# A change to a kernel

A Trainium2 kernel in raw Bass. Each change is traced through the code before it is run; then its result is given, and at the end why.

## The inputs

From the reference program:

~~~python
kernel_name = 'mk_seq_postln_d1_jaxref_r4_f3a9bd'
_drawn_inputs = setup_inputs
def setup_inputs(seed: int=0):
    np.random.seed(seed)
    _w = jnp.asarray
    def _L0_attn_setup():
        import jax, jax.numpy as jnp
        import numpy as np
        B, L, D = (2, 512, 256)
        H = 16
        DH = D // H
        def rope_tables(seq_len, dim):
            inv_freq = 1.0 / 10000.0 ** (jnp.arange(0, dim, 2, dtype=jnp.float32) / dim)
            t = jnp.arange(seq_len, dtype=jnp.float32)
            freqs = jnp.outer(t, inv_freq)
            emb = jnp.concatenate([freqs, freqs], -1)
            return (jnp.cos(emb), jnp.sin(emb))
        def rotate_half(x):
            x1, x2 = (x[..., :x.shape[-1] // 2], x[..., x.shape[-1] // 2:])
            return jnp.concatenate([-x2, x1], axis=-1)
        key = jax.random.key(seed)
        k1, k2, k3 = jax.random.split(key, 3)
        x = jax.random.normal(k1, (B, L, D), dtype=jnp.float32)
        Wqkv = jax.random.normal(k2, (D, 3 * D), dtype=jnp.float32) / np.sqrt(D)
        Wo = jax.random.normal(k3, (D, D), dtype=jnp.float32) / np.sqrt(D)
        return {'x': x, 'Wqkv': Wqkv, 'Wo': Wo}
    _L0_attn_in = _L0_attn_setup()
    def _L0_ffn_setup():
        import jax, jax.numpy as jnp
        import numpy as np
        D, H, O, E, TOPK = (256, 1024, 256, 8, 2)
        B, S = (4, 256)
        key = jax.random.key(seed)
        ks = jax.random.split(key, 12)
        std = 0.02
        return {'hidden_states': jax.random.normal(ks[0], (B, S, D), dtype=jnp.float32), 'norm_weight': jnp.ones((D,), dtype=jnp.float32), 'router_w': jax.random.normal(ks[1], (E, D), dtype=jnp.float32) * std, 'sw1': jax.random.normal(ks[2], (D, H), dtype=jnp.float32) * (1.0 / np.sqrt(D)), 'sb1': jnp.zeros((H,), dtype=jnp.float32), 'sw2': jax.random.normal(ks[3], (H, O), dtype=jnp.float32) * (1.0 / np.sqrt(H)), 'sb2': jnp.zeros((O,), dtype=jnp.float32), 'ew1': jax.random.normal(ks[4], (E, D, H), dtype=jnp.float32) * (1.0 / np.sqrt(D)), 'eb1': jnp.zeros((E, H), dtype=jnp.float32), 'ew2': jax.random.normal(ks[5], (E, H, O), dtype=jnp.float32) * (1.0 / np.sqrt(H)), 'eb2': jnp.zeros((E, O), dtype=jnp.float32)}
    _L0_ffn_in = _L0_ffn_setup()
    _d = {'L0_attn_x': _L0_attn_in['x'], 'L0_attn_Wqkv': _L0_attn_in['Wqkv'], 'L0_attn_Wo': _L0_attn_in['Wo'], 'L0_ffn_norm_weight': _L0_ffn_in['norm_weight'], 'L0_ffn_router_w': _L0_ffn_in['router_w'], 'L0_ffn_sw1': _L0_ffn_in['sw1'], 'L0_ffn_sb1': _L0_ffn_in['sb1'], 'L0_ffn_sw2': _L0_ffn_in['sw2'], 'L0_ffn_sb2': _L0_ffn_in['sb2'], 'L0_ffn_ew1': _L0_ffn_in['ew1'], 'L0_ffn_eb1': _L0_ffn_in['eb1'], 'L0_ffn_ew2': _L0_ffn_in['ew2'], 'L0_ffn_eb2': _L0_ffn_in['eb2']}
    _x0 = _d['L0_attn_x']
    _d['L0_attn_x'] = jax.random.normal(jax.random.fold_in(jax.random.key(seed), 1), (8, 512, 256), dtype=_x0.dtype)
    del _x0
    return _d
def setup_inputs(seed=0):
    import zlib
    import numpy as np
    out = dict(_drawn_inputs(seed))
    spreads = {'L0_ffn_norm_weight': (1.0, 0.2),
     'L0_ffn_sb1': (0.0, 0.1),
     'L0_ffn_sb2': (0.0, 0.1),
     'L0_ffn_eb1': (0.0, 0.1),
     'L0_ffn_eb2': (0.0, 0.1)}
    factors = {}
    for name, (base, spread) in spreads.items():
        noise = np.random.default_rng([zlib.crc32(name.encode()), seed]).standard_normal(out[name].shape)
        drawn = base * np.exp(spread * noise) if base else spread * noise
        out[name] = jnp.asarray(drawn.astype(out[name].dtype))
    for name, factor in factors.items():
        out[name] = (out[name] * factor).astype(out[name].dtype)
    return out
~~~

## The kernel

This version passes the check below. Parts that the changes do not touch are left out, as marked.

~~~python
from contextlib import ExitStack
import concourse.bass as bass
from concourse import mybir
import numpy as np
F32 = mybir.dt.float32
F32R = mybir.dt.float32r
BF16 = mybir.dt.bfloat16
U32 = mybir.dt.uint32
I32 = mybir.dt.int32
ALU = mybir.AluOpType
ACT = mybir.ActivationFunctionType
AX_X = mybir.AxisListType.X
P = 128
class Steps:
    def __init__(self, nc, ctx, tag):
        self.nc, self.ctx, self.tag = nc, ctx, tag
    def sb(self, name, shape, dt):
        return self.ctx.enter_context(self.nc.sbuf_tensor(f"{self.tag}_{name}", shape, dt))
    def ps(self, name, shape, dt):
        return self.ctx.enter_context(self.nc.psum_tensor(f"{self.tag}_{name}", shape, dt))
    def sem(self, name):
        return self.ctx.enter_context(self.nc.semaphore(f"{self.tag}_{name}"))
HEAD_DIM = 16
def attention(nc, xT, Wqkv, rope_cos, rope_sin, attn_out, slots_x, norm):
    D, T = xT.shape
    L = rope_cos.shape[1]
    DH = HEAD_DIM
    H = D // DH
    B = T // L
    NT = L // P
    DC = D // P
    G = 4
    HG = H // G
    U = G * NT
    NG = B * HG
    PAIRS = P // (2 * DH)
    HALF = P // 2
    KQ = 3 * DH
    KM = KQ + 2
    NB = 2 * D // P
    BLOCKS = B * NB
    SLOTS = 4
    BOUNCE = 4
    SCALE = float(DH) ** -0.5
    A_LEAD = U + 13
    BODY = 2 * HG
    FIRST = 1
# ... lines 48 to 57 stand in the diff
    Q_PIECES, K_PIECES = (0, 1, 0), (0, 0, 1)
    with ExitStack() as ctx:
        a = Steps(nc, ctx, "att")
        WN = Wqkv.shape[1]
        cos = a.sb("cos", [P, L], F32)
        sin = a.sb("sin", [P, L], F32)
        xt = a.sb("xt", [P, 2, DC, L], F32)
        wh = a.sb("wh", [P, DC, WN], F32R)
        wl = a.sb("wl", [P, DC, WN], F32R)
        xh = a.sb("xh", [P, 2, DC, L], F32R)
        xl = a.sb("xl", [P, 2, DC, L], F32R)
        zero = norm.acc[:, 0:8, :].rearrange("p t d -> p (t d)")
        identf = a.sb("identf", [P, P], F32)
        rc = a.sb("rc", [P, L], F32)
        rs = a.sb("rs", [P, L], F32)
        rr = a.sb("rr", [P, L], F32)
        hl = a.sb("hl", [P, 2, 2, L], F32R)
        qs = a.sb("qs", [P, SLOTS, PAIRS, L], F32R)
        ks = a.sb("ks", [P, SLOTS, PAIRS, L], F32R)
        V = a.sb("V", [P, 2, NT, H, 32], F32)
        prob = a.sb("prob", [P, PR, L], F32)
        mx = a.sb("mx", [P, 2, U], F32)
        mm = a.sb("mm", [P, P], F32)
        mrow = a.sb("mrow", [2 * U, P], F32R)
        oT = a.sb("oT", [P, L], F32)
# ... lines 83 to 95 stand in the diff
        s_wh, s_wl = a.sem("w_hi"), a.sem("w_lo")
        s_xh, s_xl = a.sem("x_hi"), a.sem("x_lo")
        s_ones = a.sem("ones_set")
        s_init = a.sem("init")
        s_zero = a.sem("slots_zeroed")
        s_amm = a.sem("score_rows")
        s_max = a.sem("row_max")
        s_bmm = a.sem("score_cols")
        s_exp = a.sem("probs")
# ... lines 105 to 107 left out
        s_onrm = a.sem("o_normed")
        s_ost = [a.sem(f"o_stored{i}") for i in range(2)]
        s_msp = a.sem("max_split")
        s_mtr = a.sem("max_turned")
        s_mev = a.sem("max_copied")
        s_mout = a.sem("max_bounced")
        s_min = a.sem("max_ready")
        s_cmm, s_rmm = a.sem("plain_projected"), a.sem("rotated_projected")
        s_cev, s_rev = a.sem("plain_copied"), a.sem("rotated_copied")
        s_rc, s_rs = a.sem("cos_part"), a.sem("sin_part")
        s_hi, s_lo = a.sem("qk_hi"), a.sem("qk_lo")
        s_out = [a.sem(f"qk_bounced{i}") for i in range(2)]
        s_stk = [a.sem(f"{n}_stacked") for n in "qk"]
        s_vmm = a.sem("v_projected")
        s_vev = a.sem("v_ready")
# ... lines 123 to 125 left out
        def wait(eng, it, s, v, per_group):
            if it is None and v <= 0:
                return
            assert v > 0, (v, s)
            eng.wait_ge(s, at(it, v, per_group))
        def groups(eng, period, after_loop=None):
            for p in range(-QK_LEAD, HEAD):
                period(p, None)
            with eng.Fori(0, PASSES) as it:
                for p in range(HEAD, HEAD + BODY):
                    period(p, it)
            if after_loop is not None:
                after_loop()
            for p in range(TAIL, NG + 1):
                period(p, None)
        def valid(i, n):
            return 0 <= i < n
        def slot_of(g):
            return (g // 2) % SLOTS
        def rows_of(half, n):
            return slice(half * HALF, half * HALF + n)
        block = ctx.enter_context(nc.Block())
        @block.sync
        def _(sp):
            x_seq = xT.rearrange("(c p) (b l) -> b p c l", p=P, l=L)
            out_seq = attn_out.rearrange("(b t p) d -> b p t d", t=NT, p=P)
            slots = slots_x.rearrange("(p r) d -> p (r d)", p=P)
            pieces = list(range(0, slots.shape[1], zero.shape[1]))
            def load_x(b):
# ... lines 155 to 177 stand in the diff
                sp.wait_ge(s_mout, 16 * (g + 1))
                if g >= 1:
                    sp.wait_ge(s_min, 32 * g)
                for half in range(2):
                    src = max_rows[g % BOUNCE, half * U:(half + 1) * U].rearrange("(m j t) q -> m j (t q)", m=2, t=NT)
                    dst = qs[half * HALF + KQ:half * HALF + KM, slot_of(g), 2 * (g % 2):2 * (g % 2) + 2, :]
                    sp.dma_start(dst.bitcast(F32), src).then_inc(s_min, 16)
            def store_out(b):
                sp.wait_ge(s_onrm, HG * (b + 1))
# ... lines 187 to 192 left out
            for p in range(-QK_LEAD, NG + 1):
                if valid(p + QK_LEAD - 1, BLOCKS):
                    stack_block(p + QK_LEAD - 1)
                if p % 4 == 2 and 2 <= (p + 6) // 4 + 2 < B:
                    b = (p + 6) // 4
                    sp.wait_ge(s_xl, b + 1)
                    load_x(b + 2)
                if p % 4 == 1 and 0 <= (p - 5) // 4 < B:
                    store_out((p - 5) // 4)
                if valid(p + 1, NG):
                    place_max(p + 1)
# ... lines 204 to 210 stand in the diff
            assert len(pieces) <= 2 * (NG - TAIL)
            sp.wait_ge(s_zero, 16 * len(pieces))
            for b in range(B - 1):
                if b >= B - 3:
                    sp.wait_ge(s_ost[b % 2], 16 * (b // 2 + 1))
                norm.load_attention(sp, attn_out, b)
            store_out(B - 1)
            for k in range(2):
                sp.wait_ge(s_ost[k], 16 * (B // 2))
        @block.gpsimd
        def _(pool):
            for k, step in enumerate((
# ... lines 223 to 229 stand in the diff
            )):
                step().then_inc(s_init, 1)
                pool.wait_ge(s_init, k + 1)
            pool.wait_ge(s_tab, 32)
            def x_lo(b, it):
                v = b + 1
                pool.wait_ge(s_xh, v if it is None else v + it * 2)
                pool.tensor_tensor(xl[:, b % 2], xt[:, b % 2], xh[:, b % 2].bitcast(F32), ALU.subtract).then_inc(s_xl, 1)
            def period(p, it):
# ... lines 239 to 244 stand in the diff
                wait(pool, it, s_rev, i + 1, 1)
                pool.tensor_tensor(rs[:, :], rs[:, :], sin[:, :], ALU.mult).then_inc(s_rs, 1)
# ... lines 247 to 263 stand in the diff
            def score_rows(n, it):
                g, m = n // U, n % U
# ... lines 266 to 325 stand in the diff
                if kt == 0:
                    wait(pe, it, s_oev, g, 1)
                    if hg == 0:
                        wait(pe, it, s_vev, NT * (b + 1), 1)
                n = g * U + kt * G
                wait(pe, it, s_exp, n + G, U)
                for j in range(G):
                    m = pe.matmul(psV[32 * j:32 * j + 32, :], V[:, b % 2, kt, hg * G + j, :], prob[:, (n + j) % PR, :],
                                  start=(kt == 0), stop=(kt == NT - 1))
                m.then_inc(s_pv, 1)
            def period(p, it):
                for u in range(U):
# ... lines 338 to 342 left out
                    if u % 2 == 0 and valid(n + A_LEAD, NG * U):
                        score_rows(n + A_LEAD, it)
                    if u % G == ADD_PV and valid(n - ADD_PV - G, NG * U):
                        add_pv((n - ADD_PV - G) // U, ((n - ADD_PV - G) % U) // G, it)
                    if u in PROJECT_QK and valid(p + QK_LEAD, BLOCKS):
                        project_qk(p + QK_LEAD, PROJECT_QK.index(u), it)
                    if u == TURN_MAX and valid(p + 1, NG):
                        turn_max(p + 1, it)
                    if u == TURN_OUT and valid(p - 1, NG):
# ... lines 352 to 359 stand in the diff
            def exps(n, it):
# ... lines 361 to 371 stand in the diff
            def copy_v(tile, it):
                b, t = tile // NT, tile % NT
                wait(act, it, s_vmm, tile + 1, 1)
# ... lines 375 to 382 stand in the diff
                wait(act, it, s_vmm, NT * (b - 1), 1)
                act.activation(xh[:, b % 2], xt[:, b % 2], ACT.Copy).then_inc(s_xh, 1)
            act.wait_ge(s_w, 16)
            act.activation(wh[:, :, :], w, ACT.Copy).then_inc(s_wh, 1)
            x_hi(0, None)
            def period(p, it):
                for u in range(U):
                    n = p * U + u
# ... lines 391 to 402 left out
        def _(dve):
# ... lines 404 to 407 left out
                done[0] += 1
            def linked(it):
                wait(dve, it, s_dve, done[0], LINKS)
            def row_max(n, it):
# ... lines 412 to 435 stand in the diff
                else:
                    linked(it)
                    if hg == 0:
                        v = 16 * (b // 2)
                        if it is not None:
                            dve.wait_ge(s_ost[b % 2], v + it * 16)
                        elif v > 0:
                            dve.wait_ge(s_ost[b % 2], v)
                    dve.tensor_tensor(ob[:, b % 2, :, hg * G * DH:(hg + 1) * G * DH].rearrange("p t (j d) -> p t j d", d=DH),
# ... lines 445 to 456 stand in the diff
                    if valid(n + A_LEAD, NG * U):
                        row_max(n + A_LEAD, it)
                    if u == SPLIT_MAX and valid(p + 1, NG):
                        split_max(p + 1, it)
                    if u == COPY_MAX and valid(p + 1, NG):
                        copy_max(p + 1, it)
                    if u in NORM_OUT and valid(p - 1, NG):
                        norm_out(p - 1, NORM_OUT.index(u), it)
# ... lines 465 to 468 left out
class NormInputs:
    def __init__(self, nc, ctx, T, L, D):
        a = Steps(nc, ctx, "pre")
        self.acc = a.sb("acc", [P, T // P, D], F32)
        self.s_at = [a.sem(f"attention_loaded{b}") for b in range(T // L)]
        self.NT = L // P
    def load_attention(self, sp, attn, b):
        src = attn.rearrange("(b t p) d -> b p t d", t=self.NT, p=P)
        sp.dma_start(self.acc[:, b * self.NT:(b + 1) * self.NT, :], src[b]).then_inc(self.s_at[b], 16)
def norm_and_route(nc, x, attn, Wo, norm_w, router_wT, sw1, sb1c, sw2, sb2, rows, given, m):
    T, D = attn.shape
    DC, NT = D // P, given.NT
    E = router_wT.shape[1]
    NB = T // (NT * P)
    TILES = NB * NT
    SWP = DC * sw1.shape[1] // 512
    SPLIT_FROM = 6
    with ExitStack() as ctx:
# ... lines 487 to 504 left out
        s_wo, s_w = a.sem("projection_weights"), a.sem("weights")
# ... lines 506 to 528 left out
        def _(sp):
# ... lines 530 to 535 left out
            for b in range(NB):
                if b >= 2:
                    sp.wait_ge(s_y, NT * (b - 1))
                if b >= 1:
                    sp.dma_start(xr[:, b % 2], x_blk[b]).then_inc(s_xr[b % 2], 16)
                if b == 1:
                    for w, src in ((sw[0], sw1), (sw[1], sw2)):
                        n = src.shape[1]
                        sp.dma_start(w[:, :, :].rearrange("p a b -> p (a b)").rearrange("p (c n) -> p c n", n=n),
                                     src.rearrange("(c p) n -> p c n", p=P)).then_inc(s_sw, 16)
# ... lines 546 to 548 left out
        def _(pool):
# ... lines 550 to 555 left out
            )):
                step().then_inc(s_id, 1)
# ... lines 558 to 560 left out
            for i in range(TILES):
                pool.wait_ge(s_x1, i + 1)
                pool.tensor_tensor(rows[:, i, :], m.acc[:, i, :], nw[:, :], ALU.mult).then_inc(s_xw, 1)
# ... lines 564 to 568 left out
            pool.wait_ge(s_xw, TILES)
            pool.wait_ge(s_swl, 2 * SWP)
        SLOTS = TILES + 8
# ... lines 572 to 619 left out
        def _(act):
            act.wait_ge(s_id, 4)
            for slot in range(SLOTS):
                turn, dev, rms, scale, norm, route = stages(slot, (0, 2, 3, 5, 6, 7))
                if turn is not None:
# ... lines 625 to 628 left out
                    act.activation(aT[:, i % 2, :], psT[i % 2][:, 0:D], ACT.Copy).then_inc(s_tcp, 1)
# ... lines 630 to 641 left out
                if scale is not None:
# ... lines 643 to 645 left out
                    act.activation(rows[:, i, :], rows[:, i, :], ACT.Identity, scale=sd[:, i % 4, 3:4]).then_inc(s_row, 1)
                if norm is not None:
                    i = norm
                    act.wait_ge(s_ntr, i + 1)
                    act.activation(m.rowsT[:, :, i * P:(i + 1) * P], psN[i % 2][:, 0:D].rearrange("p (c q) -> p c q", c=DC),
                                   ACT.Copy).then_inc(s_ncp, 1)
                if route is not None:
                    i = route
                    act.wait_ge(s_log, i + 1)
                    act.activation(m.logits[:, i, :], psL[i % 2][:, 0:E], ACT.Copy).then_inc(s_lcp, 1)
# ... lines 656 to 686 left out
class Nth:
    def __init__(self, k, it=None, base=0):
        self.k, self.it, self.base = k, it, base
# ... lines 690 to 693 left out
    def next(self):
        return Nth(self.k + 1, self.it)
    def before(self):
        return Nth(self.k - 1, self.it)
    def wait(self, eng, s, per, off):
        v = per * self.k + off
        if self.it is None:
            if v > 0:
                eng.wait_ge(s, v)
        else:
            assert v + 2 * per > 0
            eng.wait_ge(s, v + self.it * (2 * per))
class Shared:
    def __init__(self, a, m, first, buffers=1):
        self.m, self.first, self.buffers = m, first, buffers
        self.DC, self.D = m.rowsT.shape[1], m.acc.shape[2]
        self.HC = m.sb1.shape[1]
        self.BL = 2 * P
        self.xh = a.sb("xh", [P, 2, self.DC, self.BL], F32R)
        self.xl = a.sb("xl", [P, 2, self.DC, self.BL], F32R)
        self.h32 = a.sb("h32", [P, 4, self.BL], F32)
        self.hh = [a.sb(f"hh{i}", [P, self.HC, self.BL], F32R) for i in range(buffers)]
        self.hl = [a.sb(f"hl{i}", [P, self.HC, self.BL], F32R) for i in range(buffers)]
# ... lines 717 to 727 left out
    def rows_of(self, n):
        return self.m.rowsT[:, :, bass.ds(n.n * self.BL + self.first * P, self.BL)]
    def rows_hi(self, act, n):
        n.wait(act, self.up_done, self.HC, -self.HC)
        act.activation(self.xh[:, n.parity], self.rows_of(n), ACT.Copy).then_inc(self.rows_hi_ready, 1)
# ... lines 733 to 736 left out
    def up(self, pe, n, first=0, last=None):
        hi, lo, x = self.m.sw1_hi, self.m.sw1_lo, n.parity
        n.wait(pe, self.rows_lo_ready, 1, 1)
        for h in range(first, last or self.HC):
            n.wait(pe, self.relu_done, self.HC, h - 3)
            ps, cols = self.psU[h % 4][:, 0:self.BL], slice(h * P, (h + 1) * P)
# ... lines 743 to 747 left out
    def relu(self, act, n, h, rounded=True):
        n.wait(act, self.up_done, self.HC, h + 1)
        n.wait(act, self.lo_ready, self.HC, h - 3)
        src = self.psU[h % 4][:, 0:self.BL]
# ... lines 752 to 759 left out
    def hidden_lo(self, eng, n, h):
        n.wait(eng, self.relu_done, self.HC, h + 1)
        hh, hl = self.hidden_of(n)
        eng.tensor_tensor(hl[:, h, :], self.h32[:, h % 4, :], hh[:, h, :].bitcast(F32),
                          ALU.subtract).then_inc(self.lo_ready, 1)
    def down(self, pe, n, part=0, parts=1):
        hi, lo = self.m.sw2_hi, self.m.sw2_lo
        hh, hl = self.hidden_of(n)
# ... lines 768 to 770 left out
        for step in range(part * steps, (part + 1) * steps):
# ... lines 772 to 774 left out
            ps, rows = self.psD[n.parity][:, r, :], slice(r * P, (r + 1) * P)
# ... lines 776 to 784 left out
def shared_and_dispatch(nc, tri, marks, slots_x, rows, weights, m):
    TILES, E = m.logits.shape[1], m.logits.shape[2]
    NB = m.early_blocks
    RANK_AFTER = 1
    POOLED = 2
    LT = m.list_tile
    NL = m.tile_expert.shape[1]
    MOST = TILES * P // LT
    with ExitStack() as ctx:
# ... lines 794 to 800 left out
        both = a.sb("both", [P, TILES, E], F32)
        top = a.sb("top", [P, 2, TILES], F32)
        kt = a.sb("kt", [P, TILES], F32)
# ... lines 804 to 815 left out
        psR = a.ps("psR", [P, 512], F32)
        psC = a.ps("psC", [P, 512], F32)
        s_k = a.sem("constants")
        s_sig = a.sem("probabilities")
        s_both = a.sem("experts_marked")
        s_rank = a.sem("ranks")
# ... lines 822 to 828 stand in the diff
        idx = mk[:, E + MOST:E + MOST + NL]
        first = mk[:, E + MOST + NL:E + MOST + NL + TILES]
        assert marks.shape[1] == E + MOST + NL + TILES
        block = ctx.enter_context(nc.Block())
        @block.sync
# ... lines 834 to 847 left out
        def _(pe):
            def do(n):
                shared.up(pe, n)
                if n.is_number(RANK_AFTER):
# ... lines 852 to 855 left out
                    pe.matmul(psC[:, 0:TILES * E], ones[:, :], flat, start=True, stop=True).then_inc(s_rank, 1)
# ... lines 857 to 869 left out
        def _(dve):
# ... lines 871 to 898 left out
            def place():
# ... lines 900 to 916 left out
                dve.tensor_copy(m.slot[:, :, :], spot[:, :, :]).then_inc(s_slot, 1)
# ... lines 918 to 949 left out
            dve.wait_ge(s_bias, 2 * (NB - 2))
            shared.add(dve, Nth(NB - 1))
        @block.gpsimd
        def _(pool):
            for n in range(POOLED):
                for h in range(shared.HC):
                    shared.hidden_lo(pool, Nth(n), h)
# ... lines 957 to 965 stand in the diff
        E, D, HID = ew1.shape
        self.last = E - 1
        self.w1 = [a.sb("w1_0", [P, D // P, HID], F32)]
        self.w2 = [a.sb("w2_0", [P, HID // P, D], F32)]
# ... lines 970 to 979 left out
    def load_w1(self, sp, k, e):
        src = self.sources[0]
        sp.dma_start(self.w1[k][:, :, :], src[bass.ds(e, 1)].rearrange("o (c p) h -> p (o c) h", p=P)).then_inc(self.s_w1[k], 16)
    def load_b1(self, sp, k, e):
        sp.dma_start(self.b1[:, k, :], self.sources[1][bass.ds(e, 1)].rearrange("o p h -> p (o h)")).then_inc(self.s_b1[k], 16)
    def load_w2(self, sp, k, e):
        src = self.sources[2]
        sp.dma_start(self.w2[k][:, :, :], src[bass.ds(e, 1)].rearrange("o (c p) d -> p (o c) d", p=P)).then_inc(self.s_w2[k], 16)
# ... lines 988 to 993 left out
def experts(nc, slots_x, weights, slots_y, m):
    w1, w2, b1, b2 = weights.w1, weights.w2, weights.b1, weights.b2
    s_w1, s_w2, s_b1, s_b2 = weights.s_w1, weights.s_w2, weights.s_b1, weights.s_b2
    D, HID = slots_x.shape[1], w1[0].shape[2]
    DC, HC = D // P, HID // P
    LT = m.list_tile
    NL = m.tile_expert.shape[1]
# ... lines 1001 to 1003 left out
    with ExitStack() as ctx:
# ... lines 1005 to 1012 left out
        xh = a.sb("xh", [P, 2, DC, LT], F32R)
        xl = a.sb("xl", [P, 2, DC, LT], F32R)
        hh = a.sb("hh", [P, HC, LT], F32R)
        hl = a.sb("hl", [P, HC, LT], F32R)
# ... lines 1017 to 1047 left out
            def wait(self, eng, s, per_tile, off):
                v = per_tile * self.n + off
                if self.it is None:
                    if v > 0:
                        eng.wait_ge(s, v)
                else:
                    assert v > 0
                    eng.wait_ge(s, v + self.it * (2 * per_tile))
# ... lines 1056 to 1065 left out
        def _(sp):
# ... lines 1067 to 1070 left out
            def step(t):
# ... lines 1072 to 1126 left out
        def _(pe):
# ... lines 1128 to 1135 left out
            def down(t, h):
# ... lines 1137 to 1141 left out
                for r in range(RT):
                    ps, rows = psD[t.k][:, r, :], slice(r * P, (r + 1) * P)
# ... lines 1144 to 1148 left out
            def up(t, h):
# ... lines 1150 to 1155 left out
                ps, cols = psU[h // 2][:, h % 2, :], slice(h * P, (h + 1) * P)
# ... lines 1157 to 1161 left out
            def period(t):
# ... lines 1163 to 1173 left out
        def _(act):
            def rows_hi(t):
                t.wait(act, s_tr, 1, 1)
                t.wait(act, s_up, HC, -HC)
                act.activation(xh[:, t.k], psT[:, :, :], ACT.Copy).then_inc(s_xh, 1)
            def w1_hi(t, q):
# ... lines 1180 to 1182 left out
                act.activation(w1_piece(w1h, q), w1_piece(w1[t.k], q), ACT.Copy).then_inc(s_w1h, 1)
            def w2_hi(t, q):
# ... lines 1185 to 1187 left out
                act.activation(w2_piece(w2h, q), w2_piece(w2[t.k], q), ACT.Copy).then_inc(s_w2h, 1)
# ... lines 1189 to 1195 left out
            def period(t):
# ... lines 1197 to 1211 left out
        def _(dve):
            def rows_lo(t):
                t.wait(dve, s_xh, 1, 1)
                dve.tensor_tensor(xl[:, t.k], psT[:, :, :], xh[:, t.k].bitcast(F32), ALU.subtract).then_inc(s_xl, 1)
# ... lines 1216 to 1232 left out
            def period(t):
# ... lines 1234 to 1252 left out
def combine(nc, slots_y, out, m):
    T, D = out.shape
    TILES = T // P
    R, RG = 8, 8
    NB = TILES // 2 - m.early_blocks
    with ExitStack() as ctx:
# ... lines 1259 to 1267 left out
        s_g = [a.sem(f"gathered{i}") for i in range(RG)]
# ... lines 1269 to 1275 left out
        s_dve = a.sem("vector_chain")
        block = ctx.enter_context(nc.Block())
        @block.gpsimd
        def _(pool):
# ... lines 1280 to 1285 stand in the diff
        @block.vector
        def _(dve):
            done = [0]
            def link(ins):
# ... lines 1290 to 1294 left out
            for slot in range(TILES + 2):
                if slot < TILES:
                    i, r = slot, slot % R
                    dve.wait_ge(s_g[i % RG], 32 * (i // RG + 1))
                    if i >= R:
                        dve.wait_ge(s_o, i - R + 1)
                    if i >= shared.first:
                        Nth((i - shared.first) // 2).wait(dve, shared.added, 1, 1)
                    link(dve.scalar_tensor_tensor(y[:, r, :], g[:, i % RG, 0, :], m.gate[:, 0, i:i + 1], m.acc[:, i, :], ALU.mult, ALU.add))
                    dve.scalar_tensor_tensor(y[:, r, :], g[:, i % RG, 1, :], m.gate[:, 1, i:i + 1], y[:, r, :], ALU.mult, ALU.add).then_inc(s_y, 1)
# ... lines 1305 to 1330 left out
        def _(act):
            shared.rows_hi(act, Nth(0))
            act.wait_ge(s_eps, 1)
            for slot in range(TILES + 3):
# ... lines 1335 to 1344 left out
                if slot >= 3:
# ... lines 1346 to 1350 left out
                    act.activation(o[:, r, :], y[:, r, :], ACT.Identity, bias=sd[:, r, 2:3], scale=sd[:, r, 1:2]).then_inc(s_o, 1)
        @block.sync
        def _(sp):
# ... lines 1354 to 1356 left out
            for r in range(R):
                sp.wait_ge(s_st[r], 16 * (TILES // R))
# ... lines 1359 to 1369 left out
        for i, cols in enumerate((HID, D)):
# ... lines 1371 to 1384 left out
        self.slot = a.sb("slot", [P, 2, n], U32)
        self.tile_expert = a.sb("tile_expert", [P, lists], I32)
def layer(nc, x, xT, Wqkv, rope_cos, rope_sin, Wo, norm_w, router_wT, sw1, sb1c, sw2, sb2,
          ew1, eb1c, ew2, eb2, tri, marks, out):
    T, D = x.shape
    E = ew1.shape[0]
    LT = 256
    slots = (2 * T + E * (LT - 1)) // LT * LT
    attn = nc.dram_tensor("attn_rows", (T, D), F32, kind="Internal").ap()
    slots_x = nc.dram_tensor("slots_x", (slots, D), F32, kind="Internal").ap()
    slots_y = nc.dram_tensor("slots_y", (slots, D), F32, kind="Internal").ap()
    with ExitStack() as ctx:
# ... lines 1397 to 1399 left out
        weights = ExpertWeights(nc, ctx, ew1, eb1c, ew2, eb2)
        with nc.sbuf_tensor("all_rows", [P, T // P, D], F32) as rows:
# ... lines 1402 to 1405 left out
def kernel(L0_attn_x, L0_attn_Wqkv, L0_attn_Wo, L0_ffn_norm_weight, L0_ffn_router_w, L0_ffn_sw1, L0_ffn_sb1,
# ... lines 1407 to 1409 left out
    x = np.asarray(L0_attn_x)
    B, L, D = x.shape
    T = B * L
    x2 = np.ascontiguousarray(x.reshape(T, D))
    E, _, HID = L0_ffn_ew1.shape
    DH, LT = HEAD_DIM, 256
    inv = (1.0 / np.float32(10000.0) ** (np.arange(0, DH, 2, dtype=np.float32) / np.float32(DH))).astype(np.float32)
# ... lines 1417 to 1431 stand in the diff
    marks = np.concatenate([
        np.arange(E, 0, -1), LT * np.arange(T // LT), np.arange(lists), np.arange(T // P) > 0,
    ]).astype(np.float32)
    marks = np.ascontiguousarray(np.broadcast_to(marks, (P, marks.size)))
    arrays = {
        "x": x2,
        "xT": np.ascontiguousarray(x2.T),
        "Wqkv": np.ascontiguousarray(np.asarray(L0_attn_Wqkv)[:, order]),
# ... lines 1440 to 1461 left out
~~~

## The check

Each version is built for the chip and then run in the instruction-level simulator with its race detector on. The run must end, and the outputs must be finite and agree with the reference within bounds. A version can fail by a data race, a semaphore race, a deadlock, NaN or inf, wrong values, a read of memory that it has not written, or a refusal by the build. The simulator fills memory that was never written with NaN and refuses most reads of bytes that still belong to an earlier tile.

## Change 1, to the kernel above

~~~diff
--- before.py
+++ after.py
@@ -48,10 +48,10 @@
     PASSES = (NG - FIRST - 1) // BODY
     HEAD, TAIL = FIRST, FIRST + PASSES * BODY
     QK_LEAD, V_LEAD = 6, 4
-    PROJECT_QK, EVICT_QK = (1, 2, 3), (3, 4)
-    SPLIT_MAX, TURN_MAX, COPY_MAX = 4, 6, 7
-    COPY_OUT, TURN_OUT, NORM_OUT = 5, 8, (10, 11)
-    PROJECT_V, COPY_V, SPLIT_X = 9, 11, 14
+    PROJECT_QK, EVICT_QK = (0, 1, 6, 7), (2, 8)
+    SPLIT_MAX, TURN_MAX, COPY_MAX = 3, 4, 5
+    COPY_OUT, TURN_OUT, NORM_OUT = 5, 10, (11, 12)
+    PROJECT_V, COPY_V, SPLIT_X = 13, 14, 1
     ADD_PV = 2
     PR = 8
     assert NT == HG == NB and NG % BODY == 0 and U == 16 and PAIRS == 4 and A_LEAD % 2 == 1
@@ -83,13 +83,13 @@
         rden = a.sb("rden", [P, U], F32)
         ob = a.sb("ob", [P, 2, NT, D], F32)
         w = prob[:, :, :].rearrange("p n l -> p (n l)")[:, 0:DC * WN].rearrange("p (c n) -> p c n", c=DC)
-        qk_rows = nc.dram_tensor("qk_rows", (BOUNCE, P, 2, L), F32, kind="Internal").ap()
+        qk_rows = nc.dram_tensor("qk_rows", (BOUNCE, 2, 3, HALF, L), F32, kind="Internal").ap()
         max_rows = nc.dram_tensor("max_rows", (BOUNCE, 2 * U, P), F32, kind="Internal").ap()
         psA = [a.ps(f"psA{i}", [P, L], F32) for i in range(3)]
-        A_BANK = [0, 1, 2] * 5 + [1]
-        psB = [a.ps(f"psB{i}", [P, L], F32) for i in range(2)]
+        BANK = [0, 1, 2] * 5 + [1]
+        psB = [a.ps(f"psB{i}", [P, L], F32) for i in range(3)]
         psV = a.ps("psV", [P, L], F32)
-        psX = [a.ps(f"psX{i}", [P, L], F32) for i in range(2)]
+        psX = a.ps("psX", [P, L], F32)
         s_w = a.sem("w_loaded")
         s_tab = a.sem("tables_loaded")
         s_x = [a.sem(f"x_loaded{i}") for i in range(2)]
@@ -155,23 +155,25 @@
                 sp.dma_start(xt[:, b % 2, :, :], x_seq[b]).then_inc(s_x[b % 2], 16)
             def stack_block(i):
                 hb, kind = i // 2, i % 2
-                sp.wait_ge(s_out[kind], 16 * (hb + 1))
+                sp.wait_ge(s_out[kind], 96 * (hb + 1))
                 if hb == 0:
                     sp.wait_ge(s_ones, 2)
                 if hb >= SLOTS:
                     sp.wait_ge(s_bmm, 2 * U * (hb - SLOTS + 1))
                 if hb >= 1:
-                    sp.wait_ge(s_stk[kind], 96 * hb)
+                    sp.wait_ge(s_stk[kind], 32 * hb)
                 for half in range(2):
-                    src = qk_rows[i % BOUNCE, half * HALF:(half + 1) * HALF].rearrange("(j d) m l -> m d j l", d=DH)
-                    for m, piece in enumerate((Q_PIECES, K_PIECES)[kind]):
-                        dst = (qs, ks)[kind][half * HALF + m * DH:half * HALF + (m + 1) * DH, hb % SLOTS, :, :]
-                        sp.dma_start(dst.bitcast(F32), src[piece]).then_inc(s_stk[kind], 16)
+                    src = qk_rows[i % BOUNCE, half].rearrange("m (d j) l -> (m d) j l", j=PAIRS)
+                    dst = (qs, ks)[kind][rows_of(half, KQ), hb % SLOTS, :, :]
+                    sp.dma_start(dst.bitcast(F32), src).then_inc(s_stk[kind], 16)
             def bounce_block(i):
                 sp.wait_ge(s_lo, i + 1)
                 if i >= BOUNCE:
-                    sp.wait_ge(s_stk[i % 2], 96 * ((i - BOUNCE) // 2 + 1))
-                sp.dma_start(qk_rows[i % BOUNCE], hl[:, i % 2].bitcast(F32)).then_inc(s_out[i % 2], 16)
+                    sp.wait_ge(s_stk[i % 2], 32 * ((i - BOUNCE) // 2 + 1))
+                for half in range(2):
+                    for m, piece in enumerate((Q_PIECES, K_PIECES)[i % 2]):
+                        src = hl[half * HALF:(half + 1) * HALF, i % 2, piece, :]
+                        sp.dma_start(qk_rows[i % BOUNCE, half, m], src.bitcast(F32)).then_inc(s_out[i % 2], 16)
             def place_max(g):
                 sp.wait_ge(s_mev, g + 1)
                 sp.dma_start(max_rows[g % BOUNCE], mrow[:, :].bitcast(F32)).then_inc(s_mout, 16)
@@ -204,7 +206,7 @@
                 if valid(p + QK_LEAD, BLOCKS):
                     bounce_block(p + QK_LEAD)
                 if p >= TAIL:
-                    sp.wait_ge(s_init, 3)
+                    sp.wait_ge(s_init, 6)
                     for c in pieces[2 * (p - TAIL):2 * (p - TAIL) + 2]:
                         n = min(zero.shape[1], slots.shape[1] - c)
                         sp.dma_start(slots[:, c:c + n], zero[:, 0:n]).then_inc(s_zero, 16)
@@ -223,7 +225,6 @@
                 lambda: pool.memset(identf[:, :], 0.0),
                 lambda: pool.affine_select(out=identf[:, :], in_=identf[:, :], compare_op=ALU.not_equal, fill=1.0,
                                            base=0, pattern=[[-1, P]], channel_multiplier=1),
-                lambda: pool.memset(zero, 0.0),
                 lambda: pool.memset(mm[:, :], 0.0),
                 lambda: pool.memset(V[:, :, :, :, DH + 1:], 0.0),
                 lambda: pool.memset(V[:, :, :, :, DH:DH + 1], 1.0),
@@ -239,6 +240,8 @@
                 i = p + QK_LEAD
                 if not valid(i, BLOCKS):
                     return
+                if i % NB == NB - 1 and valid(i + 1, BLOCKS):
+                    x_lo(i // NB + 1, it)
                 hi, lo = hl[:, i % 2, 0, :], hl[:, i % 2, 1, :]
                 wait(pool, it, s_cev, i + 1, 1)
                 pool.tensor_tensor(rc[:, :], rc[:, :], cos[:, :], ALU.mult).then_inc(s_rc, 1)
@@ -247,17 +250,15 @@
                 wait(pool, it, s_rc, i + 1, 1)
                 wait(pool, it, s_rs, i + 1, 1)
                 pool.tensor_tensor(rr[:, :], rc[:, :], rs[:, :], ALU.add)
-                v = 16 * (i // 2)
+                v = 96 * (i // 2)
                 if it is not None:
-                    pool.wait_ge(s_out[i % 2], v + it * (16 * BODY // 2))
+                    pool.wait_ge(s_out[i % 2], v + it * (96 * BODY // 2))
                 elif v > 0:
                     pool.wait_ge(s_out[i % 2], v)
                 pool.tensor_tensor(hi, rc[:, :], rs[:, :], ALU.add).then_inc(s_hi, 1)
                 wait(pool, it, s_hi, i + 1, 1)
                 pool.tensor_tensor(lo, rr[:, :], hi.bitcast(F32), ALU.subtract).then_inc(s_lo, 1)
-                if i % NB == NB - 1 and valid(i + 1, BLOCKS):
-                    x_lo(i // NB + 1, it)
-            groups(pool, period)
+            groups(pool, period, lambda: pool.memset(zero, 0.0).then_inc(s_init, 1))
         @block.tensor
         def _(pe):
             pe.wait_ge(s_wl, 1)
@@ -266,60 +267,63 @@
                 pair, qt, half = 2 * (g % 2) + m // 8, m % 8 // 2, m % 2
                 if m == 0 and g % 2 == 0:
                     for kind in range(2):
-                        wait(pe, it, s_stk[kind], 96 * (g // 2 + 1), 48)
-                back = next(d for d in range(1, U) if A_BANK[(n - d) % U] == A_BANK[n % U])
+                        wait(pe, it, s_stk[kind], 32 * (g // 2 + 1), 16)
+                back = next(d for d in range(1, U) if BANK[(n - d) % U] == BANK[n % U])
                 wait(pe, it, s_max, n - back + 1, U)
                 part, slot = rows_of(half, KQ), slot_of(g)
-                pe.matmul(psA[A_BANK[n % U]][:, :], qs[part, slot, pair, qt * P:(qt + 1) * P], ks[part, slot, pair, :],
+                pe.matmul(psA[BANK[n % U]][:, :], qs[part, slot, pair, qt * P:(qt + 1) * P], ks[part, slot, pair, :],
                           start=True, stop=True).then_inc(s_amm, 1)
             def score_cols(n, it):
                 g, u = n // U, n % U
                 kt, pair, half = u // G, 2 * (g % 2) + u % G // 2, u % 2
                 if u == 0:
                     wait(pe, it, s_min, 32 * (g + 1), 32)
-                wait(pe, it, s_exp, n - 1, U)
+                back = next(d for d in range(1, U) if BANK[(n - d) % U] == BANK[n % U])
+                wait(pe, it, s_exp, n - back + 1, U)
                 part, slot = rows_of(half, KM), slot_of(g)
-                pe.matmul(psB[n % 2][:, :], ks[part, slot, pair, kt * P:(kt + 1) * P], qs[part, slot, pair, :],
+                pe.matmul(psB[BANK[n % U]][:, :], ks[part, slot, pair, kt * P:(kt + 1) * P], qs[part, slot, pair, :],
                           start=True, stop=True).then_inc(s_bmm, 1)
             def freed(it, s, v, most):
                 wait(pe, it, s, v if it is not None else min(v, most), 1)
             def project_qk(i, step, it):
                 b, t = i // NB, i % NB
-                x = b % 2
+                rot = step // 2
                 if step == 0:
-                    freed(it, s_cev, i, BLOCKS)
+                    freed(it, s_rev, i, BLOCKS)
                     freed(it, s_vev, i - QK_LEAD + V_LEAD, NT * B)
                     if t == 0:
                         pe.wait_ge(s_xl, b + 1 if it is None else b + 1 + it * 2)
-                for n in range(4 * step, 4 * step + 4):
-                    rot, c, term = n // 6, n // 3 % DC, n % 3
-                    if n == 6:
-                        freed(it, s_rev, i, BLOCKS)
-                    cols = slice((2 * t + rot) * P, (2 * t + rot + 1) * P)
-                    weights, rows = ((wh, xh), (wh, xl), (wl, xh))[term]
-                    m = pe.matmul(psX[rot][:, :], weights[:, c, cols], rows[:, x, c, :], start=(n % 6 == 0), stop=(n % 6 == 5))
-                    if n % 6 == 5:
-                        m.then_inc(s_rmm if rot else s_cmm, 1)
+                elif step == 2:
+                    freed(it, s_cev, i + 1, BLOCKS)
+                    freed(it, s_mev, i - QK_LEAD + 2, NG)
+                c, cols = step % 2, slice((2 * t + rot) * P, (2 * t + rot + 1) * P)
+                for term, (weights, rows) in enumerate(((wh, xh), (wh, xl), (wl, xh))):
+                    m = pe.matmul(psX[:, :], weights[:, c, cols], rows[:, b % 2, c, :],
+                                  start=(c == 0 and term == 0), stop=(c == DC - 1 and term == 2))
+                if c == DC - 1:
+                    m.then_inc(s_rmm if rot else s_cmm, 1)
             def turn_max(g, it):
-                freed(it, s_rev, g - 1 + QK_LEAD + 1, BLOCKS)
+                freed(it, s_cev, g + QK_LEAD, BLOCKS)
                 wait(pe, it, s_msp, g + 1, 1)
                 if it is None and g == 0:
-                    pe.wait_ge(s_init, 6)
-                pe.transpose(psX[1][:, 0:P], mm[:, :], identf[:, :]).then_inc(s_mtr, 1)
+                    pe.wait_ge(s_init, 5)
+                pe.transpose(psX[:, 0:P], mm[:, :], identf[:, :]).then_inc(s_mtr, 1)
             def turn_out(g, it):
                 freed(it, s_mev, g + 3, NG)
+                freed(it, s_rev, g + 1 + QK_LEAD + 1, BLOCKS)
                 wait(pe, it, s_oev, g + 1, 1)
                 for qt in range(NT):
-                    m = pe.transpose(psX[1][:, qt * P:(qt + 1) * P], oT[:, qt * P:(qt + 1) * P], identf[:, :])
+                    m = pe.transpose(psX[:, qt * P:(qt + 1) * P], oT[:, qt * P:(qt + 1) * P], identf[:, :])
                 m.then_inc(s_otr, 1)
             def project_v(tile, it):
                 b, t = tile // NT, tile % NT
-                freed(it, s_cev, tile - V_LEAD + QK_LEAD + 1, BLOCKS)
+                freed(it, s_rev, tile - V_LEAD + QK_LEAD + 1, BLOCKS)
+                freed(it, s_onrm, tile - V_LEAD, NG)
                 rows, cols = slice(t * P, (t + 1) * P), slice(2 * NB * P, WN)
                 for c in range(DC):
-                    pe.matmul(psX[0][:, 0:D], xh[:, b % 2, c, rows], wh[:, c, cols], start=(c == 0), stop=False)
-                    pe.matmul(psX[0][:, 0:D], xh[:, b % 2, c, rows], wl[:, c, cols], start=False, stop=False)
-                    m = pe.matmul(psX[0][:, 0:D], xl[:, b % 2, c, rows], wh[:, c, cols], start=False, stop=(c == DC - 1))
+                    pe.matmul(psX[:, 0:D], xh[:, b % 2, c, rows], wh[:, c, cols], start=(c == 0), stop=False)
+                    pe.matmul(psX[:, 0:D], xh[:, b % 2, c, rows], wl[:, c, cols], start=False, stop=False)
+                    m = pe.matmul(psX[:, 0:D], xl[:, b % 2, c, rows], wh[:, c, cols], start=False, stop=(c == DC - 1))
                 m.then_inc(s_vmm, 1)
             def add_pv(g, kt, it):
                 b, hg = g // HG, g % HG
@@ -352,8 +356,6 @@
                         turn_out(p - 1, it)
                     if u == PROJECT_V and valid(p + V_LEAD, NT * B):
                         project_v(p + V_LEAD, it)
-                if valid(p - 1, NG):
-                    wait(pe, it, s_onrm, p, 1)
             groups(pe, period)
         @block.scalar
         def _(act):
@@ -361,11 +363,11 @@
                 wait(act, it, s_bmm, n + 1, U)
                 if n % G == 0:
                     wait(act, it, s_pv, n // G + 1 - PR // G, NT)
-                act.activation(prob[:, n % PR, :], psB[n % 2][:, :], ACT.Exp, scale=SCALE).then_inc(s_exp, 1)
+                act.activation(prob[:, n % PR, :], psB[BANK[n % U]][:, :], ACT.Exp, scale=SCALE).then_inc(s_exp, 1)
             def evict_qk(i, rot, it):
                 wait(act, it, s_rmm if rot else s_cmm, i + 1, 1)
                 wait(act, it, s_hi, i, 1)
-                act.activation((rs if rot else rc)[:, :], psX[rot][:, :], ACT.Copy).then_inc(s_rev if rot else s_cev, 1)
+                act.activation((rs if rot else rc)[:, :], psX[:, :], ACT.Copy).then_inc(s_rev if rot else s_cev, 1)
             def copy_out(g, it):
                 wait(act, it, s_pv, NT * (g + 1), NT)
                 act.activation(oT[:, :], psV[:, :], ACT.Copy).then_inc(s_oev, 1)
@@ -375,8 +377,8 @@
                 if t == 0:
                     wait(act, it, s_pv, NT * HG * (b - 1), NT)
                 if it is None and tile == 0:
-                    act.wait_ge(s_init, 6)
-                act.activation(V[:, b % 2, t, :, 0:DH], psX[0][:, 0:D].rearrange("p (h d) -> p h d", d=DH), ACT.Copy).then_inc(s_vev, 1)
+                    act.wait_ge(s_init, 5)
+                act.activation(V[:, b % 2, t, :, 0:DH], psX[:, 0:D].rearrange("p (h d) -> p h d", d=DH), ACT.Copy).then_inc(s_vev, 1)
             def x_hi(b, it):
                 v = 16 * (b // 2 + 1)
                 act.wait_ge(s_x[b % 2], v if it is None else v + it * 16)
@@ -412,24 +414,24 @@
                 wait(dve, it, s_amm, n + 1, U)
                 g, m = n // U, n % U
                 c = m % 2 * (U // 2) + m // 2
-                dve.reduce_max(mx[:, g % 2, c:c + 1], psA[A_BANK[n % U]][:, :], AX_X).then_inc(s_max, 1)
+                dve.reduce_max(mx[:, g % 2, c:c + 1], psA[BANK[n % U]][:, :], AX_X).then_inc(s_max, 1)
             def split_max(g, it):
                 m = mx[:, g % 2, :].rearrange("p (h c) -> p h c", h=2)
                 pieces = mm[:, 0:2 * U].rearrange("p (h m c) -> p m h c", h=2, m=2)
                 wait(dve, it, s_max, U * (g + 1), U)
                 wait(dve, it, s_mtr, g, 1)
                 if it is None and g == 0:
-                    dve.wait_ge(s_init, 4)
+                    dve.wait_ge(s_init, 3)
                 link(dve.tensor_scalar(pieces[:, 0].bitcast(F32R), m, -1.0, None, ALU.mult))
                 linked(it)
                 dve.scalar_tensor_tensor(pieces[:, 1].bitcast(F32R), m, -1.0, pieces[:, 0], ALU.mult, ALU.subtract).then_inc(s_msp, 1)
             def copy_max(g, it):
                 wait(dve, it, s_mtr, g + 1, 1)
                 wait(dve, it, s_mout, 16 * g, 16)
-                dve.tensor_copy(mrow[:, :], psX[1][0:2 * U, 0:P]).then_inc(s_mev, 1)
+                dve.tensor_copy(mrow[:, :], psX[0:2 * U, 0:P]).then_inc(s_mev, 1)
             def norm_out(g, k, it):
                 b, hg = g // HG, g % HG
-                o = psX[1][:, :].rearrange("p (n c) -> p n c", c=32)
+                o = psX[:, :].rearrange("p (n c) -> p n c", c=32)
                 if k == 0:
                     wait(dve, it, s_otr, g + 1, 1)
                     link(dve.reciprocal(rden[:, :], o[:, :, DH]))
@@ -445,12 +447,12 @@
                                       o[:, :, 0:DH].rearrange("p (t j) d -> p t j d", j=G),
                                       rden[:, :].rearrange("p (t j) -> p t j", j=G).unsqueeze(3).to_broadcast([P, NT, G, DH]),
                                       ALU.mult).then_inc(s_onrm, 1)
-            for half in range(2):
-                dve.memset(ks[half * HALF + 32:half * HALF + HALF, :, :, :].bitcast(F32), 1.0).then_inc(s_ones, 1)
             dve.wait_ge(s_wh, 1)
             dve.tensor_tensor(wl[:, :, :], w, wh[:, :, :].bitcast(F32), ALU.subtract).then_inc(s_wl, 1)
             dve.wait_ge(s_xh, 1)
             dve.tensor_tensor(xl[:, 0], xt[:, 0], xh[:, 0].bitcast(F32), ALU.subtract).then_inc(s_xl, 1)
+            for half in range(2):
+                dve.memset(ks[half * HALF + 32:half * HALF + HALF, :, :, :].bitcast(F32), 1.0).then_inc(s_ones, 1)
             def period(p, it):
                 for u in range(U):
                     n = p * U + u
@@ -822,7 +824,7 @@
         s_bias = a.sem("bias_added")
         s_slot = a.sem("slots")
         s_tile = a.sem("tile_experts")
-        s_sc = a.sem("rows_scattered")
+        s_sc = [a.sem(f"rows_scattered{i}") for i in range(2)]
         s_dve = a.sem("vector_chain")
         rev = mk[:, 0:E]
         thr = mk[:, E:E + MOST]
@@ -957,9 +959,12 @@
             pool.wait_ge(s_slot, 1)
             for i in range(TILES):
                 for k in range(2):
+                    if i >= 1:
+                        pool.wait_ge(s_sc[k], 16 * i)
                     pool.indirect_dma_start(slots_x, bass.IndirectOffsetOnAxis(ap=m.slot[:, k, i:i + 1], axis=0),
-                                            rows[:, i, :], None).then_inc(s_sc, 16)
-            pool.wait_ge(s_sc, 16 * 2 * TILES)
+                                            rows[:, i, :], None).then_inc(s_sc[k], 16)
+            for k in range(2):
+                pool.wait_ge(s_sc[k], 16 * TILES)
 class ExpertWeights:
     def __init__(self, nc, ctx, ew1, eb1c, ew2, eb2):
         a = Steps(nc, ctx, "ew")
@@ -1280,6 +1285,8 @@
             for i in range(TILES):
                 if i >= RG:
                     pool.wait_ge(s_y, i - RG + 1)
+                if i >= 2:
+                    pool.wait_ge(s_g[(i - 2) % RG], 32 * ((i - 2) // RG + 1))
                 for k in range(2):
                     pool.indirect_dma_start(g[:, i % RG, k, :], None, slots_y,
                                             bass.IndirectOffsetOnAxis(ap=m.slot[:, k, i:i + 1], axis=0)).then_inc(s_g[i % RG], 16)
@@ -1417,15 +1424,14 @@
     angles = np.outer(np.arange(L, dtype=np.float32), inv).astype(np.float32)
     angles = np.concatenate([angles, angles], -1)
     signs = np.where(np.arange(DH) < DH // 2, -1.0, 1.0).astype(np.float32)
+    half, d, pair = np.unravel_index(np.arange(P), (2, DH, P // (2 * DH)))
     def by_row(t):
-        return np.ascontiguousarray(np.tile(t.astype(np.float32).T, (P // DH, 1)))
-    d = np.arange(DH)
+        return np.ascontiguousarray(t.astype(np.float32).T[d])
     order = []
     for first in range(0, D // DH, P // DH):
-        heads = first + np.concatenate([np.arange(0, P // DH, 2), np.arange(1, P // DH, 2)])
         for part in range(2):
             for within in (d, (d + DH // 2) % DH):
-                order.append((part * D + heads[:, None] * DH + within[None, :]).ravel())
+                order.append(part * D + (first + 2 * pair + half) * DH + within)
     order = np.concatenate(order + [np.arange(2 * D, 3 * D)])
     tri = np.triu(np.ones((P, P), np.float32), 1)
     lists = (2 * T + E * (LT - 1)) // LT
~~~

### Trace

1. The hunks in order.
- Slot constants move.
- `qk_rows` is re-laid, `psB` gains a third bank, and the two `psX` banks become one.
- `stack_block` and `bounce_block` change DMA counts: `s_out` 96 and `s_stk` 32 per block.
- The zero fill waits for `s_init` 6, and the `zero` memset moves behind the Pool loop.
- `x_lo` moves to the start of the Pool period.
- `score_cols` takes `BANK`. All of PE's `psX` users get new waits.
- `wait(pe, it, s_onrm, p, 1)` at the end of PE's period goes.
- ACT and DVE follow the names, and the `ks` memset moves later.
- `s_sc` is split by k, and the gathers gain a wait.
- Host row order changes.

2. Sizes: B=8, L=512, D=256, so H=16, NT=4, HG=4, U=16, NG=BLOCKS=32, PASSES=(32-2)//8=3, HEAD=1, TAIL=25. PSUM is 3+3+1+1 = 8 tiles of 2 KiB, which is all eight banks.

3. Does the new row order agree with the stacking? Row r is half*64 + d*4 + pair, and the host uses head `first + 2 * pair + half`. The source `"m (d j) l -> (m d) j l"` has m stride 64·L and d stride 4·L, so m and d merge into 48 rows. The tables use `t.T[d]`. Before, pair j of a half was also head 2j+half, so values agree.

4. Do the DMA counts agree? Bouncing issues 2·3 DMAs, 96 per block; stacking issues 2, 32 per block. Pool's `hi` for block i waits for `s_out` at 96·(i//2), so the previous block of that kind has landed before `s_lo` lets the next one go. In the loop the step is 96·8/2 = 384, four blocks of each kind. PE's `s_stk` step is 16 per group, 8·16 = 4·32. No count is reachable by a different increment.

5. `s_init`: five steps remain in the printed list (identf twice, mm, V twice). `split_max` needs mm, the third step; `turn_max` and `copy_v` need 5. The sixth comes from `after_loop`. SP first asks for 6 at p=25, after `bounce_block(31)`, whose `s_lo` 32 comes from Pool's tail, later than the memset in Pool order. There is no cycle.

6. `x_lo` at the head of block 3 (p=-3) waits only for `s_xh` 2. `x_hi(b)` waits for load b and `s_vmm` 4(b-1), meaning the tiles of b-2 are projected. None of these needs block 3's rotation. The line calling `x_hi` is left out, but `SPLIT_X = 1` only brings it earlier.

7. `psB` with three banks: for u=0..15 the banks are 0,1,2,…,0,1,2,1. At u=15 back is 2 (u=13), at u=0 it is 4 (u=12 of the previous group), at u=1 it is 2 (u=15). `n - back + 1` counts exactly the exp that read that bank.

8. Now the single `psX`. Order in a middle period, p=10:
- steps 0,1 project plain block 16, evicted at u=2;
- `turn_max(11)` at u=4, copied at u=5;
- steps 2,3 at 6 and 7, evicted at 8;
- `turn_out(9)` at 10, read by `norm_out(9)` at 11 and 12;
- `project_v(14)` at 13, copied at 14.

Waits: step 0 has `s_rev` 16 and `s_vev` 14; `turn_max` has `s_cev` 17; step 2 has `s_mev` 12; `turn_out` has `s_mev` 12 and `s_rev` 17; `project_v` has `s_rev` 17 and `s_onrm` 10. Each names the previous reader. The middle closes.

9. The tail drops users one at a time. `project_qk` ends after p=25, `project_v` after p=27, `turn_max` after p=30, while `turn_out` runs to p=32. What replaces the missing waits?
- p=26, `turn_max(27)` follows `project_v(29)` of p=25, read by ACT in `copy_v` at u=14. It waits for `s_cev` 32 and `s_msp` 28, neither an ACT fact about `copy_v`. But PE's `add_pv` at u=2 of p=26 is for n=412 and waits for `s_exp` 416, the exp of n=415. ACT is a strict FIFO and, if its unseen call sits at slot 414, `copy_v` precedes that exp.
- p=28, 29, 30: `turn_max(p+1)` follows `norm_out(p-2)`, a DVE read. Its `s_msp` comes from `split_max(p+1)`, which DVE executes at u=3 of period p, after that `norm_out`. DVE is strict FIFO, so this closes too.

10. p=31: `valid(32, 32)` is false, so no `turn_max`. PE goes to `turn_out(30)`. The last reader of `psX` is `norm_out(29)`, run by DVE in period 30 at u=11 and 12. The waits are `s_mev` min(33,32)=32, `s_rev` 32 and `s_oev` 31. `s_mev` 32 is `copy_max(31)`, in period 30 at u=5: before `norm_out(29)` in DVE's queue. `s_rev` and `s_oev` come from ACT.

11. Is there another path from `norm_out(29)` to PE? It ends in `s_onrm` 30.
- `s_onrm` waits: `project_v` (last tile 31, p=27) and SP's `store_out`, which asks for 28 at p=29 and for 32 after the loop.
- `score_rows` waits for `s_max`, but its last n is 511, at slot about 482, in period 30 near u=2.
- `score_cols` for group 31 waits for `s_min`, which comes from `copy_max(31)`; SP behind it has only seen `s_onrm` 28.
- `add_pv` waits for `s_exp`, `s_oev`, `s_vev`, all ACT; ACT's shown tail functions wait for `s_bmm`, `s_pv`, `s_vmm`, `s_cmm`, `s_rmm` and `s_hi`, none from DVE.

So nothing orders the DVE reads of `psX` in `norm_out(29)` before PE's transposes write it. The same holds at p=32: `turn_out(31)` against `norm_out(30)`. The removed end-of-period wait asked for `s_onrm` p, exactly `norm_out(p-1)`, and it was not confined to the periods with `project_v`. Lines 338 to 342 in PE's period are left out, yet the functions they can call have no such wait.

12. What does it cost on the chip? The Trainium skill's PSUM page makes a TensorE write and a VectorE read of one bank and quadrant at the same time a collision that hardware does not arbitrate. Usually a whole period separates the two, so values would mostly survive; the order is still only timing.

13. Remaining places. `ks` memset starts at partitions 32 and 96, and `stack_block` waits for `s_ones` 2. Scatters wait for 16·i on their own `s_sc[k]`, so one is in flight per semaphore. The gather wait for i-2 asks for the full 32 per use, already issued. These are sound.

14. Weighing: the printed code leaves two tail writes of `psX` unordered with earlier vector reads, on every schedule as a missing edge. Everything else closes. The forecast is a data race on PSUM, reported at `turn_out` in the last periods; the remaining doubt is whether the detector flags accesses that lie far apart in simulated time.

Verdict before the run: it fails with a data race (chance of passing: 21 in 100).

### Result

The version failed with a data race.

~~~text
PsumBankConflict: PSUM bank conflict (core 0): PE WRITE(att_psX) and the earlier DVE READ(att_psX) both use PSUM bank 7, partitions 0-31, and nothing orders them: the earlier instruction is DVE instruction #672 and engine PE is only synchronized with DVE instructions through #670.
Prior Instruction I-5394 : DVE TensorTensor wait:S[att_vector_chain]>=62 out=[dt.float32@att_ob_set+1088:[[2048, 128], [256, 4], [1, 64]]] in=[dt.float32@att_psX_set:[[512, 128], [32, 16], [1, 16]], dt.float32@att_rden_set:[[16, 128], [1, 16], [0, 16]]] op=AluOpType.mult  update:S[att_o_normed]++1
Current Instruction I-3226 :  PE Matmult wait:S[att_o_copied]>=31 out=[dt.float32@att_psX_set:[[512, 128], [1, 128]]] in=[dt.float32@att_identf_set:[[128, 128], [1, 128]], dt.float32@att_oT_set:[[512, 128], [1, 128]]] start_tensor_calc=True stop_tensor_calc=True is_transpose=True tile_size=(128, 128) tile_position=(0, 0) 
~~~

## Trying a fix

Steps 10 and 11 already found this. `att_vector_chain` 62 is 32 `split_max` links plus 30 reciprocals, so DVE #672 is the multiply of `norm_out(29)`; `att_o_copied` 31 marks `turn_out(30)`. Synchronization through #670 fits `copy_max(31)`. The repair must make tail `turn_out(g)` wait for `s_onrm` g, which also covers `turn_out(31)`.

~~~diff
--- before.py
+++ after.py
@@ -312,4 +312,6 @@
                 freed(it, s_mev, g + 3, NG)
                 freed(it, s_rev, g + 1 + QK_LEAD + 1, BLOCKS)
+                if it is None:
+                    wait(pe, it, s_onrm, g, 1)
                 wait(pe, it, s_oev, g + 1, 1)
                 for qt in range(NT):
~~~

At p=31 and 32 PE now waits for `s_onrm` 30 and 31, so both reads of `norm_out(g-1)` precede the transposes. DVE issues them a period earlier, so no cycle forms. In the loop the previous `project_v` supplies the order, and the guard avoids the assertion at g=0. No memory is added. The remaining risk is a hidden fault in the later stages, whose zero fill, scatters and gathers also changed; their printed counts agree. Chance of passing: 85 in 100.

The patched version passed the check.

The run confirms that the patch cures the race; it was not run on a chip. Only the waits at p=31 and 32 add order, so no part of the change goes. "must make tail `turn_out(g)` wait" is too strong: an end-of-period wait would also do. Reading chain value 62 rests on the partly left-out `link`. `turn_max(29)` against `copy_v(31)` still leans on left-out call positions, though this run reported nothing there.

## Why change 1 failed

The deciding rule is in the message: same bank and partitions, nothing ordering them. The Trainium skill's PSUM page says hardware does not arbitrate such an overlap. Before the change, `wait(pe, it, s_onrm, p, 1)` at the end of period 30 asked for 30 and protected the next `turn_out`. Whether a chip would reach the overlap across 14 slots was not tested.

The trace in hindsight. Steps 10 and 11 decided it. Step 9 is false at one period: "p=28, 29, 30: `turn_max(p+1)` follows `norm_out(p-2)`" holds for 29 and 30, but at p=28 the previous user of `psX` is `project_v(31)` from p=27, read by `copy_v`. The argument given for p=26 serves there instead: `add_pv` at u=2 of p=28 waits for `s_exp` 448, again on the assumption that `copy_v` is called at u=14. The step also passes over p=27, where `turn_max(28)` follows `project_v(30)` in the same way, with `s_exp` 432. Step 12's "a whole period separates the two" is 14 slots, from u=12 to u=10. Steps 6 and 9 rested on left-out calls of `x_hi` and `copy_v`. The second pair of step 11, `turn_out(31)` against `norm_out(30)`, is ordered in the patched version by the same new line. The result settles the doubt of step 14 for this pair: the detector flags it although the slots lie 14 apart; the message prints no times.

To carry over. When a wait at the end of every period is replaced by waits inside the users of a shared PSUM bank, run the tail periods by hand: a user that drops out takes its wait with it, and the next writer then needs an order after the last reader from somewhere else, most plainly a wait of its own.
